# A change to a kernel

A Trainium2 kernel in Tile for eight cores. Each change is traced through the code before it is run; then its result is given, and at the end why.

## The reference

~~~python
import numpy as np
import jax
import jax.numpy as jnp
def _softmax(x, axis=-1):
    return jax.nn.softmax(x, axis=axis)
def _gelu(x):
    return jax.nn.gelu(x, approximate=True)
def _silu(x):
    return jax.nn.silu(x)
def _sigmoid(x):
    return jax.nn.sigmoid(x)
def _layernorm(x, axis=-1, eps=1e-05):
    m = jnp.mean(x, axis=axis, keepdims=True)
    v = jnp.var(x, axis=axis, keepdims=True)
    return (x - m) / jnp.sqrt(v + eps)
def _scatter_add(tgt, idx, src, axis=0):
    return tgt.at[idx].add(src)
def _segment_sum(src, seg, n):
    return jax.ops.segment_sum(src, seg, n)
kernel_name = 'mk_recurrent_d1_jaxref_r4_894da2'
def setup_float32(seed: int=0):
    np.random.seed(seed)
    _w = jnp.asarray
    def _L0_attn_setup():
        import jax, jax.numpy as jnp
        import numpy as np
        HIDDEN = 512
        KEY = 512
        EPS = 1e-05
        key = jax.random.key(0)
        k1, k2, k3 = jax.random.split(key, 3)
        B, S = (4, 512)
        x = jax.random.normal(k1, (B, S, HIDDEN), dtype=jnp.float32)
        bq = 1.0 / np.sqrt(HIDDEN)
        qkv = jax.random.uniform(k2, (HIDDEN, KEY * 3), minval=-bq, maxval=bq, dtype=jnp.float32)
        bo = 1.0 / np.sqrt(KEY)
        o_proj = jax.random.uniform(k3, (KEY, HIDDEN), minval=-bo, maxval=bo, dtype=jnp.float32)
        gamma = jnp.ones((HIDDEN,), dtype=jnp.float32)
        beta = jnp.zeros((HIDDEN,), dtype=jnp.float32)
        return {'x': x, 'qkv': qkv, 'o_proj': o_proj, 'gamma': gamma, 'beta': beta}
    _L0_attn_in = _L0_attn_setup()
    def _L0_ffn_setup():
        import jax, jax.numpy as jnp
        import numpy as np
        from jax import lax
        E = 8
        K = 2
        D = 512
        H = 352
        NS = 2
        B, T = (2, 512)
        EPS = 1e-20
        HS = H * NS
        def _silu(v):
            return v * jax.nn.sigmoid(v)
        key = jax.random.key(0)
        ks = jax.random.split(key, 8)
        s = 0.02
        return {'x': jax.random.normal(ks[0], (B, T, D), jnp.float32), 'router_w': jax.random.normal(ks[1], (E, D), jnp.float32) * 0.006, 'wg': jax.random.normal(ks[2], (E, D, H), jnp.float32) * s, 'wu': jax.random.normal(ks[3], (E, D, H), jnp.float32) * s, 'wd': jax.random.normal(ks[4], (E, H, D), jnp.float32) * s, 'sg': jax.random.normal(ks[5], (D, HS), jnp.float32) * s, 'su': jax.random.normal(ks[6], (D, HS), jnp.float32) * s, 'sd': jax.random.normal(ks[7], (HS, D), jnp.float32) * s}
    _L0_ffn_in = _L0_ffn_setup()
    _d = {'L0_attn_x': _L0_attn_in['x'], 'L0_attn_qkv': _L0_attn_in['qkv'], 'L0_attn_o_proj': _L0_attn_in['o_proj'], 'L0_attn_gamma': _L0_attn_in['gamma'], 'L0_attn_beta': _L0_attn_in['beta'], 'L0_ffn_router_w': _L0_ffn_in['router_w'], 'L0_ffn_wg': _L0_ffn_in['wg'], 'L0_ffn_wu': _L0_ffn_in['wu'], 'L0_ffn_wd': _L0_ffn_in['wd'], 'L0_ffn_sg': _L0_ffn_in['sg'], 'L0_ffn_su': _L0_ffn_in['su'], 'L0_ffn_sd': _L0_ffn_in['sd']}
    _x0 = _d['L0_attn_x']
    _d['L0_attn_x'] = jax.random.normal(jax.random.fold_in(jax.random.key(0), 1), (4, 1024, 512), dtype=_x0.dtype)
    del _x0
    return _d
def reference_float32(L0_attn_x, L0_attn_qkv, L0_attn_o_proj, L0_attn_gamma, L0_attn_beta, L0_ffn_router_w, L0_ffn_wg, L0_ffn_wu, L0_ffn_wd, L0_ffn_sg, L0_ffn_su, L0_ffn_sd):
    def _L0_attn_ref(x, qkv, o_proj, gamma, beta):
        import jax, jax.numpy as jnp
        import numpy as np
        HIDDEN = 512
        KEY = 512
        EPS = 1e-05
        residual = x
        mu = jnp.mean(x, axis=-1, keepdims=True)
        var = jnp.mean((x - mu) ** 2, axis=-1, keepdims=True)
        x_norm = (x - mu) / jnp.sqrt(var + EPS) * gamma + beta
        q = x_norm @ qkv[:, :KEY]
        k = x_norm @ qkv[:, KEY:2 * KEY]
        v = x_norm @ qkv[:, 2 * KEY:]
        scale = 1.0 / jnp.sqrt(jnp.float32(KEY))
        scores = jnp.einsum('bsk,btk->bst', q, k) * scale
        S_len = x.shape[1]
        causal = jnp.tril(jnp.ones((S_len, S_len), dtype=bool))
        scores = jnp.where(causal[None], scores, -jnp.inf)
        attn = jax.nn.softmax(scores, axis=-1)
        out = attn @ v
        out = out @ o_proj
        return out + residual
    def _L0_ffn_ref(x, router_w, wg, wu, wd, sg, su, sd):
        import jax, jax.numpy as jnp
        import numpy as np
        from jax import lax
        E = 8
        K = 2
        D = 512
        H = 352
        NS = 2
        B, T = (2, 512)
        EPS = 1e-20
        HS = H * NS
        def _silu(v):
            return v * jax.nn.sigmoid(v)
        b, t, d = x.shape
        xf = x.reshape(b * t, d)
        n = xf.shape[0]
        gates = jax.nn.softmax(xf @ router_w.T, axis=-1)
        topv, topi = lax.top_k(gates, K)
        masked = jnp.zeros_like(gates).at[jnp.arange(n)[:, None], topi].set(topv)
        masked = masked / (masked.sum(axis=-1, keepdims=True) + EPS)
        def step(acc, p):
            wg_e, wu_e, wd_e, g_e = p
            y = _silu(xf @ wg_e) * (xf @ wu_e) @ wd_e
            return (acc + y * g_e[:, None], None)
        routed, _ = lax.scan(step, jnp.zeros_like(xf), (wg, wu, wd, masked.T))
        shared = _silu(xf @ sg) * (xf @ su) @ sd
        return (routed + shared).reshape(b, t, d)
    x = L0_attn_x
    xn = _layernorm(x, axis=-1)
    s = _L0_attn_ref(xn, L0_attn_qkv, L0_attn_o_proj, L0_attn_gamma, L0_attn_beta)
    g = _silu(_L0_ffn_ref(xn, L0_ffn_router_w, L0_ffn_wg, L0_ffn_wu, L0_ffn_wd, L0_ffn_sg, L0_ffn_su, L0_ffn_sd))
    x = x + s * g
    return x
_drawn_inputs = setup_float32
def setup_float32(seed=0):
    import zlib
    import numpy as np
    out = dict(_drawn_inputs(seed))
    spreads = {'L0_attn_gamma': (1.0, 0.6), 'L0_attn_beta': (0.0, 0.8)}
    factors = {'L0_attn_qkv': 8.0,
     'L0_attn_o_proj': 8.0,
     'L0_ffn_router_w': 4.543,
     'L0_ffn_wg': 3.986,
     'L0_ffn_wu': 3.902,
     'L0_ffn_wd': 3.905}
    for name, (base, spread) in spreads.items():
        noise = np.random.default_rng([zlib.crc32(name.encode()), seed]).standard_normal(out[name].shape)
        drawn = base * np.exp(spread * noise) if base else spread * noise
        out[name] = jnp.asarray(drawn.astype(out[name].dtype))
    for name, factor in factors.items():
        out[name] = (out[name] * factor).astype(out[name].dtype)
    return out
def setup_inputs():
    return {k: jnp.asarray(v).astype(jnp.bfloat16) for k, v in setup_float32(0).items()}
def reference(**inputs):
    out = reference_float32(**{k: v.astype(jnp.float32) for k, v in inputs.items()})
    return jax.tree.map(lambda v: v.astype(jnp.bfloat16), out)
~~~

## The kernel

This version passes the check below. Lines that stand in the diff are not repeated here, as marked.

~~~python
import numpy as np
import concourse.bass as bass
import concourse.tile as tile
from concourse import mybir
from concourse.libnrt import (
    PhysicalAddress,
    get_dma_mask_from_physical,
    logical_to_physical_core_id,
)
from concourse.masks import make_identity
BF = mybir.dt.bfloat16
FH = mybir.dt.float16
F32 = mybir.dt.float32
ALU = mybir.AluOpType
ACT = mybir.ActivationFunctionType
PSUM = bass.MemoryType.PSUM
P = 128
D = 512
KT = 4
E = 8
H = 352
HS = 704
NJ = 4
EPS = 1e-5
NEG = -1e30
SCALE = 1.0 / float(np.sqrt(512.0))
HT = [(0, 128), (128, 128), (256, 96)]
C = 176
# ... lines 29 to 34 stand in the diff
def kernel(tc, ins, outs):
    nc = tc.nc
    x = ins["L0_attn_x"]
    qkv = ins["L0_attn_qkv"]
    out = outs[0]
    pid = nc.sync.partition_id()
    half = nc.sync.snap(pid % 2)
    half2 = nc.sync.snap(1 - half)
# ... lines 43 to 55 stand in the diff
        x_oth = cp.tile([P, NJ, D], BF, name="x_oth")
# ... lines 57 to 64 stand in the diff
        sd = cp.tile([P, 6, D], BF, name="sd", tag="L2")
# ... lines 66 to 72 stand in the diff
        hsel = cp.tile([P, 1], F32, name="hsel")
        nc.sync.dma_start(out=hsel[:], in_=hsel_tab[bass.ds(half, 1)].rearrange("o p c -> (o p) c"))
        gam = cp.tile([P, KT], BF, name="gam")
        bet = cp.tile([P, KT], BF, name="bet")
        with nc.allow_non_contiguous_dma(reason="tiny"):
            nc.sync.dma_start(out=gam[:], in_=ins["L0_attn_gamma"].rearrange("(k p) -> p k", p=P))
            nc.sync.dma_start(out=bet[:], in_=ins["L0_attn_beta"].rearrange("(k p) -> p k", p=P))
        wqkv = cp.tile([P, KT, 3 * D], BF, name="wqkv")
        nc.sync.dma_start(out=wqkv[:], in_=qkv.rearrange("(k p) h -> p k h", p=P))
        wg, wu, wd = [], [], []
        for e in range(E):
            g_ = cp.tile([P, KT, H], BF, name="wg_", tag="wg", bufs=3)
            u_ = cp.tile([P, KT, H], BF, name="wu_", tag="wu", bufs=3)
            d_ = cp.tile([P, 3, D], BF, name="wd_", tag="wd", bufs=3)
            wg.append(g_); wu.append(u_); wd.append(d_)
        def load_expert(e):
            nc.sync.dma_start(out=wg[e][:], in_=ins["L0_ffn_wg"][e].rearrange("(k p) h -> p k h", p=P))
            nc.sync.dma_start(out=wu[e][:], in_=ins["L0_ffn_wu"][e].rearrange("(k p) h -> p k h", p=P))
            nc.sync.dma_start(out=wd[e][:, 0:2, :], in_=ins["L0_ffn_wd"][e, 0:256, :].rearrange("(k p) h -> p k h", p=P))
            nc.sync.dma_start(out=wd[e][0:96, 2, :], in_=ins["L0_ffn_wd"][e, 256:352, :])
        for e in range(3):
            load_expert(e)
        idb = cp.tile([P, P], BF, name="idb")
        make_identity(nc, idb[:])
        idh = cp.tile([P, P], FH, name="idh")
        nc.vector.tensor_copy(idh[:], idb[:])
        mhalf = cp.tile([P, NJ], F32, name="mhalf")
        nc.gpsimd.memset(mhalf[:], -0.5)
        tri = cp.tile([P, P], BF, name="tri")
        nc.gpsimd.memset(tri[:], 1.0)
        nc.gpsimd.affine_select(
            out=tri[:], in_=tri[:], compare_op=ALU.is_gt, fill=0.0,
            base=0, pattern=[[1, P]], channel_multiplier=-1,
        )
        ones = cp.tile([P, P], BF, name="ones")
        nc.gpsimd.memset(ones[:], 1.0)
        ioe_i = cp.tile([P, E], mybir.dt.int32, name="ioe_i")
        nc.gpsimd.iota(ioe_i[:], pattern=[[1, E]], base=0, channel_multiplier=0)
        ioe = cp.tile([P, E], F32, name="ioe")
# ... lines 112 to 118 stand in the diff
            ve = cp.tile([P, NJ], F32, name=f"ve{which}")
            r1 = cp.tile([P, NJ], F32, name=f"r1{which}")
            for j in range(NJ):
                st = wp.tile([P, 6], F32, name="st")
                nc.vector.bn_stats(st[:], xt(j))
                nc.vector.bn_aggr(mv[:, j, :], st[:])
                nc.vector.tensor_scalar(out=ve[:, j : j + 1], in0=mv[:, j, 1:2], scalar1=EPS, scalar2=None, op0=ALU.add)
                nc.gpsimd.tensor_tensor(out=r1[:, j : j + 1], in0=ve[:, j : j + 1], in1=mhalf[:, j : j + 1], op=ALU.pow)
                if which == 0:
                    nc.vector.tensor_scalar(
                        out=xn[:, j, :], in0=xt(j), scalar1=mv[:, j, 0:1], scalar2=r1[:, j : j + 1],
                        op0=ALU.subtract, op1=ALU.mult)
            return mv, r1
        def second(xt, which, mv, r1):
            r2 = cp.tile([P, NJ], F32, name=f"r2{which}")
            v2 = cp.tile([P, NJ], F32, name=f"v2{which}")
            nc.vector.tensor_tensor(out=v2[:], in0=r1[:], in1=r1[:], op=ALU.mult)
            nc.vector.tensor_tensor(out=v2[:], in0=v2[:], in1=mv[:, :, 1], op=ALU.mult)
            nc.vector.tensor_scalar(out=v2[:], in0=v2[:], scalar1=EPS, scalar2=None, op0=ALU.add)
            nc.gpsimd.tensor_tensor(out=r2[:], in0=v2[:], in1=mhalf[:], op=ALU.pow)
            nc.vector.tensor_tensor(out=r2[:], in0=r2[:], in1=r1[:], op=ALU.mult)
            for j in range(NJ):
                nc.vector.tensor_scalar(
                    out=xh[:, 2 * j + which, :], in0=xt(j), scalar1=mv[:, j, 0:1], scalar2=r2[:, j : j + 1],
                    op0=ALU.subtract, op1=ALU.mult)
        def transp(dst, src, ident, dt, eng):
            pt = ps1.tile([P, KT, P], dt, name="pt", tag="mm")
            for k in range(KT):
                nc.tensor.transpose(pt[:, k, :], src[:, k * P : (k + 1) * P], ident)
            if eng == "v":
                nc.vector.tensor_copy(dst, pt[:])
            else:
                nc.scalar.copy(dst, pt[:])
        rwT = cp.tile([P, KT, E], BF, name="rwT")
        pw = ps1.tile([P, KT, E], BF, name="pw", tag="mm")
        for k in range(KT):
            nc.tensor.transpose(pw[:, k, :], rw_sb[:, k * P : (k + 1) * P], idb[0:E, 0:E])
        nc.vector.tensor_copy(rwT[:], pw[:])
        xrT = cp.tile([P, KT, NJ * P], BF, name="xrT", tag="a4")
        for j in range(NJ):
            transp(xrT[:, :, j * P : (j + 1) * P], x_own[j], idb[:], BF, "s")
        plg = ps1.tile([P, NJ + 1, E], F32, name="plg", tag="mm")
        for j in range(NJ):
            for k in range(KT):
                nc.tensor.matmul(plg[:, j, :], lhsT=xrT[:, k, j * P : (j + 1) * P], rhs=rwT[:, k, :],
                                 start=(k == 0), stop=(k == KT - 1))
        for k in range(KT):
            nc.tensor.matmul(plg[:, NJ, :], lhsT=ones[:], rhs=rwT[:, k, :], start=(k == 0), stop=(k == KT - 1))
        own = lambda j: x_own[j][:]
        mv0, r10 = stats(own, 0)
        xnT = cp.tile([P, KT, NJ * P], FH, name="xnT", tag="b4")
# ... lines 170 to 186 stand in the diff
        oh = cp.tile([P, 2, NJ, E], F32, name="oh")
        nc.vector.tensor_tensor(
            out=oh[:].rearrange("p s j e -> p (s j) e"),
            in0=idf[:].rearrange("p s j -> p (s j)").unsqueeze(2).broadcast_to([P, 2 * NJ, E]),
            in1=ioe[:].unsqueeze(1).broadcast_to([P, 2 * NJ, E]), op=ALU.is_equal)
        mm_ = cp.tile([P, NJ, E], BF, name="mm_")
        nc.vector.tensor_tensor(out=mm_[:], in0=oh[:, 0], in1=oh[:, 1], op=ALU.add)
        prk = ps1.tile([P, NJ, E], F32, name="prk", tag="mm")
        nc.tensor.matmul(prk[:], lhsT=tri[:], rhs=mm_[:], start=True, stop=False)
        for j in range(NJ - 1):
            nc.tensor.matmul(prk[:, j + 1 :, :], lhsT=ones[:],
                             rhs=mm_[:, j : j + 1, :].broadcast_to([P, NJ - 1 - j, E]),
                             start=False, stop=(j == NJ - 2))
        ovf = cp.tile([P, NJ, E], F32, name="ovf")
        nc.vector.tensor_scalar(out=ovf[:], in0=prk[:], scalar1=float(C), scalar2=BIG, op0=ALU.is_ge, op1=ALU.mult)
        nc.vector.tensor_tensor(out=ovf[:], in0=ovf[:], in1=prk[:], op=ALU.add)
        nc.vector.tensor_tensor(out=ovf[:], in0=ovf[:], in1=ioc[:].unsqueeze(1).broadcast_to([P, NJ, E]), op=ALU.add)
        for s in range(2):
            nc.vector.tensor_tensor(out=oh[:, s], in0=oh[:, s], in1=ovf[:], op=ALU.mult)
        sf = cp.tile([P, 2, NJ], F32, name="sf")
# ... lines 207 to 252 stand in the diff
        second(oth, 1, mv1, r11)
        gamf = cp.tile([P, KT], F32, name="gamf")
        betf = cp.tile([P, KT], F32, name="betf")
        nc.vector.tensor_copy(gamf[:], gam[:])
        nc.vector.tensor_copy(betf[:], bet[:])
        mask = cp.tile([P, 2 * P], BF, name="mask")
        nc.gpsimd.memset(mask[:], 0.0)
        nc.gpsimd.affine_select(
            out=mask[:, 0:P], in_=mask[:, 0:P], compare_op=ALU.is_ge, fill=NEG,
            base=0, pattern=[[-1, P]], channel_multiplier=1,
        )
        nc.vector.tensor_scalar(out=mask[:, P:], in0=mask[:, P:], scalar1=hsel[:], scalar2=None, op0=ALU.add)
        xhT = cp.tile([P, KT, 2 * NJ * P], FH, name="xhT")
        for t in range(2 * NJ):
            transp(xhT[:, :, t * P : (t + 1) * P], xh[:, t, :], idh[:], FH, "v" if t % 2 else "s")
        wkT = cp.tile([P, KT, D], BF, name="wkT", tag="a4")
        for t in range(KT):
            transp(wkT[:, :, t * P : (t + 1) * P], wqkv[:, t, D : 2 * D], idb[:], BF, "s")
        xg = cp.tile([P, KT, NJ * P], FH, name="xg")
        xho = xhT[:].rearrange("p k (j s q) -> p k j s q", s=2, q=P)
        for k in range(KT):
            nc.vector.tensor_scalar(out=xg[:, k, :].rearrange("p (j q) -> p j q", q=P), in0=xho[:, k, :, 0, :],
                                    scalar1=gamf[:, k : k + 1], scalar2=betf[:, k : k + 1], op0=ALU.mult, op1=ALU.add)
        qT = cp.tile([P, KT, NJ * P], FH, name="qT", tag="b4")
        q2 = cp.tile([P, KT, NJ * P], FH, name="q2")
        for t in range(KT):
            pq = ps1.tile([P, D], F32, name="pq", tag="mm")
            for k in range(KT):
                nc.tensor.matmul(pq[:], lhsT=wqkv[:, k, t * P : (t + 1) * P], rhs=xg[:, k, :], start=(k == 0), stop=(k == KT - 1))
            nc.scalar.activation(qT[:, t, :], pq[:], ACT.Copy, scale=SCALE)
        for t in range(KT):
            pq = ps1.tile([P, D], F32, name="pq", tag="mm")
# ... lines 285 to 416 stand in the diff
~~~

## The check

Each version is built for the chip and then run in the instruction-level simulator with its race detector on. The run must end, and the outputs must be finite and agree with the reference within bounds. A version can fail by a data race, a semaphore race, a deadlock, NaN or inf, wrong values, a read of memory that it has not written, or a refusal by the build. The simulator fills memory that was never written with NaN and refuses most reads of bytes that still belong to an earlier tile. Tile gives a tile its slot at its first write; tiles of one tag take their slots in the order in which the code first writes them, while other ready work may be reordered; a deadlock over slots is found when the kernel is built.

## Change 1, to the kernel above

~~~diff
--- before.py
+++ after.py
@@ -29,6 +29,7 @@
 NS = C * E
 NT = NS // 128
 BIG = 65536.0
+DX = D + 2 * E
 ST = [(i * 128, min(128, HS - i * 128)) for i in range(6)]
 def input_shard_spec():
     return {"L0_attn_x": (("core_a", "core_b"), None, None)}
@@ -43,13 +44,12 @@
     hsel_tab = nc.inline_tensor(
         np.stack([np.full((P, 1), NEG, np.float32), np.zeros((P, 1), np.float32)])
     )
-    xd = nc.dram_tensor("xd_slots", [NS, D], FH)
+    xd = nc.dram_tensor("xd_slots", [NS, DX], FH)
     yd = nc.dram_tensor("yd_slots", [NS, D], BF)
     with (
         tc.sbuf_pool(name="const", bufs=1) as cp,
         tc.sbuf_pool(name="work", bufs=2) as wp,
-        tc.tile_pool(name="ps2", bufs=2, space=PSUM) as ps2,
-        tc.tile_pool(name="ps1", bufs=4, space=PSUM) as ps1,
+        tc.tile_pool(name="ps1", bufs=8, space=PSUM) as ps1,
     ):
         xv = x[0].rearrange("(j h p) d -> h p j d", j=NJ, h=2, p=P)
         x_own = [cp.tile([P, D], BF, name=f"x_own{j}") for j in range(NJ)]
@@ -57,8 +57,8 @@
         for j in range(NJ):
             nc.sync.dma_start(out=x_own[j][:], in_=xv[bass.ds(half, 1), :, j, :].rearrange("o p d -> (o p) d"))
         rw_sb = cp.tile([E, D], BF, name="rw_sb")
-        nc.sync.dma_start(out=rw_sb[:], in_=ins["L0_ffn_router_w"][:, :])
-        zt = cp.tile([P, D], FH, name="zt")
+        nc.scalar.dma_start(out=rw_sb[:], in_=ins["L0_ffn_router_w"][:, :])
+        zt = cp.tile([P, DX], FH, name="zt")
         nc.vector.memset(zt[:], 0.0)
         sg = cp.tile([P, KT, HS], BF, name="sg", tag="L0")
         su = cp.tile([P, KT, HS], BF, name="su", tag="L1")
@@ -66,7 +66,7 @@
         nc.sync.dma_start(out=sg[:], in_=ins["L0_ffn_sg"].rearrange("(k p) h -> p k h", p=P))
         nc.sync.dma_start(out=su[:], in_=ins["L0_ffn_su"].rearrange("(k p) h -> p k h", p=P))
         zero = nc.sync.dma_start(out=xd.ap().rearrange("(t p) d -> p t d", p=P),
-                                 in_=zt[:].unsqueeze(1).broadcast_to([P, NT, D]))
+                                 in_=zt[:].unsqueeze(1).broadcast_to([P, NT, DX]))
         nc.sync.dma_start(out=sd[:, 0:5, :], in_=ins["L0_ffn_sd"][0:640, :].rearrange("(k p) h -> p k h", p=P))
         nc.sync.dma_start(out=sd[0:64, 5, :], in_=ins["L0_ffn_sd"][640:704, :])
         nc.sync.dma_start(out=x_oth[:], in_=xv[bass.ds(half2, 1)].rearrange("o p j d -> (o p) j d"))
@@ -112,7 +112,9 @@
         ioc = cp.tile([P, E], F32, name="ioc")
         nc.vector.tensor_copy(ioe[:], ioe_i[:])
         nc.vector.tensor_scalar(out=ioc[:], in0=ioe[:], scalar1=float(C), scalar2=None, op0=ALU.mult)
-        xn = cp.tile([P, NJ, D], FH, name="xn")
+        xs = cp.tile([P, NJ, DX], FH, name="xs")
+        xn = xs[:, :, 0:D]
+        gates = xs[:, :, D:].bitcast(F32)
         xh = cp.tile([P, 2 * NJ, D], FH, name="xh")
         def stats(xt, which):
             mv = cp.tile([P, NJ, 2], F32, name=f"mv{which}")
@@ -170,17 +172,20 @@
         for j in range(NJ):
             transp(xnT[:, :, j * P : (j + 1) * P], xn[:, j, :], idh[:], FH, "s")
         sumw = cp.tile([P, E], F32, name="sumw")
-        nc.vector.tensor_copy(sumw[:], plg[:, NJ, :])
+        nc.scalar.copy(sumw[:], plg[:, NJ, :])
         lg = cp.tile([P, NJ, E], F32, name="lg")
+        lg2 = cp.tile([P, NJ, E], F32, name="lg2")
         nmr = cp.tile([P, NJ], F32, name="nmr")
+        SH = [P, NJ, E]
         nc.vector.scalar_tensor_tensor(out=nmr[:], in0=mv0[:, :, 0], scalar=-1.0, in1=r10[:], op0=ALU.mult, op1=ALU.mult)
+        nc.vector.tensor_tensor(out=lg[:], in0=plg[:, 0:NJ, :], in1=r10[:].unsqueeze(2).broadcast_to(SH), op=ALU.mult)
+        nc.vector.tensor_tensor(out=lg2[:], in0=sumw[:].unsqueeze(1).broadcast_to(SH), in1=nmr[:].unsqueeze(2).broadcast_to(SH), op=ALU.mult)
+        nc.vector.tensor_tensor(out=lg[:], in0=lg[:], in1=lg2[:], op=ALU.add)
         top = cp.tile([P, NJ, 8], F32, name="top")
         idx = cp.tile([P, NJ, 8], mybir.dt.uint32, name="idx")
         for j in range(NJ):
-            nc.vector.tensor_scalar(out=lg[:, j, :], in0=plg[:, j, :], scalar1=r10[:, j : j + 1], scalar2=None, op0=ALU.mult)
-            nc.vector.scalar_tensor_tensor(out=lg[:, j, :], in0=sumw[:], scalar=nmr[:, j : j + 1], in1=lg[:, j, :],
-                                           op0=ALU.mult, op1=ALU.add)
             nc.vector.max(top[:, j, :], lg[:, j, :])
+        for j in range(NJ):
             nc.vector.max_index(idx[:, j, :], top[:, j, :], lg[:, j, :])
         idf = cp.tile([P, 2, NJ], F32, name="idf")
         nc.vector.tensor_copy(idf[:].rearrange("p s j -> p j s"), idx[:, :, 0:2])
@@ -207,46 +212,51 @@
         nc.vector.tensor_reduce(out=sf[:], in_=oh[:], axis=mybir.AxisListType.X, op=ALU.add)
         slot = cp.tile([P, 2, NJ], mybir.dt.int32, name="slot")
         nc.vector.tensor_copy(slot[:], sf[:])
+        ssum = cp.tile([P, NJ], F32, name="ssum")
+        ex = cp.tile([P, NJ, E], F32, name="ex")
+        ev = cp.tile([P, NJ, E], F32, name="ev")
+        den = cp.tile([P, NJ], F32, name="den")
+        nc.vector.tensor_tensor(out=ev[:], in0=lg[:], in1=top[:, :, 0:1].broadcast_to(SH), op=ALU.subtract)
+        nc.scalar.activation(ex[:], ev[:], ACT.Exp)
+        nc.vector.tensor_reduce(out=ssum[:], in_=ex[:], axis=mybir.AxisListType.X, op=ALU.add)
+        nc.vector.tensor_tensor(out=ex[:], in0=ex[:], in1=mm_[:], op=ALU.mult)
+        nc.vector.tensor_reduce(out=den[:], in_=ex[:], axis=mybir.AxisListType.X, op=ALU.add)
+        nc.vector.scalar_tensor_tensor(out=den[:], in0=ssum[:], scalar=1e-20, in1=den[:], op0=ALU.mult, op1=ALU.add)
+        nc.vector.reciprocal(den[:], den[:])
+        nc.vector.tensor_scalar(out=den[:], in0=den[:], scalar1=0.5, scalar2=None, op0=ALU.mult)
+        nc.vector.tensor_tensor(out=gates, in0=ex[:], in1=den[:].unsqueeze(2).broadcast_to(SH), op=ALU.mult)
         scat = []
         for j in range(NJ):
             for s in range(2):
                 d = nc.gpsimd.indirect_dma_start(
                     out=xd.ap(), out_offset=bass.IndirectOffsetOnAxis(ap=slot[:, s, j : j + 1], axis=0),
-                    in_=xn[:, j, :], in_offset=None, bounds_check=NS - 1, oob_is_err=False)
+                    in_=xs[:, j, :], in_offset=None, bounds_check=NS - 1, oob_is_err=False)
                 for o in scat:
                     tc.declare_no_dep(d.ins, o.ins, reason="slots are distinct")
                 scat.append(d)
-        negm = cp.tile([P, NJ], F32, name="negm")
-        ssum = cp.tile([P, NJ], F32, name="ssum")
-        ex = cp.tile([P, NJ, E], F32, name="ex")
-        gt = cp.tile([P, 2, NJ], F32, name="gt")
-        den = cp.tile([P, NJ], F32, name="den")
-        nc.vector.tensor_scalar(out=negm[:], in0=top[:, :, 0], scalar1=-1.0, scalar2=None, op0=ALU.mult)
-        for j in range(NJ):
-            nc.scalar.activation(ex[:, j, :], lg[:, j, :], ACT.Exp, bias=negm[:, j : j + 1], accum_out=ssum[:, j : j + 1])
-            nc.scalar.activation(gt[:, 1, j : j + 1], top[:, j, 1:2], ACT.Exp, bias=negm[:, j : j + 1])
-        nc.vector.tensor_scalar(out=den[:], in0=ssum[:], scalar1=1e-20, scalar2=1.0, op0=ALU.mult, op1=ALU.add)
-        nc.vector.tensor_tensor(out=den[:], in0=den[:], in1=gt[:, 1, :], op=ALU.add)
-        nc.vector.tensor_scalar(out=den[:], in0=den[:], scalar1=2.0, scalar2=None, op0=ALU.mult)
-        nc.vector.reciprocal(gt[:, 0, :], den[:])
-        nc.vector.tensor_tensor(out=gt[:, 1, :], in0=gt[:, 1, :], in1=gt[:, 0, :], op=ALU.mult)
-        acc = cp.tile([P, NJ, D], F32, name="acc")
+        acc = cp.tile([P, NJ, D], BF, name="acc")
         hS = cp.tile([P, 6, NJ * P], BF, name="hS", tag="L3")
         for i, (o, n) in enumerate(ST):
-            gu = ps2.tile([P, 2, D], F32, name="gu", tag="big")
+            gu = [ps1.tile([P, D], F32, name="gu", tag="mm") for _ in range(2)]
             for s, w in ((0, sg), (1, su)):
                 for k in range(KT):
-                    nc.tensor.matmul(gu[0:n, s, :], lhsT=w[:, k, o : o + n], rhs=xnT[:, k, :],
+                    nc.tensor.matmul(gu[s][0:n, :], lhsT=w[:, k, o : o + n], rhs=xnT[:, k, :],
                                      start=(k == 0), stop=(k == KT - 1))
             sl = wp.tile([P, D], BF, name="sl")
-            nc.scalar.activation(sl[0:n, :], gu[0:n, 0, :], ACT.Silu)
-            nc.vector.tensor_tensor(out=hS[0:n, i, :], in0=sl[0:n, :], in1=gu[0:n, 1, :], op=ALU.mult)
+            nc.scalar.activation(sl[0:n, :], gu[0][0:n, :], ACT.Silu)
+            nc.vector.tensor_tensor(out=hS[0:n, i, :], in0=sl[0:n, :], in1=gu[1][0:n, :], op=ALU.mult)
         for j in range(NJ):
             py = ps1.tile([P, D], F32, name="py", tag="mm")
             for i, (o, n) in enumerate(ST):
                 nc.tensor.matmul(py[:], lhsT=hS[0:n, i, j * P : (j + 1) * P], rhs=sd[0:n, i, :],
                                  start=(i == 0), stop=(i == len(ST) - 1))
             nc.scalar.activation(acc[:, j, :], py[:], ACT.Copy, scale=0.5)
+        land = [cp.tile([P, 7, D], BF, name=f"land{j}", tag=f"L{j}") for j in range(NJ)]
+        for j in range(NJ):
+            nc.gpsimd.memset(land[j][:], 0.0)
+        yg = [cp.tile([P, 2, D], BF, name=f"yg{j}") for j in range(NJ)]
+        for j in range(NJ):
+            nc.gpsimd.memset(yg[j][:], 0.0)
         oth = lambda j: x_oth[:, j, :]
         mv1, r11 = stats(oth, 1)
         second(own, 0, mv0, r10)
@@ -285,132 +295,170 @@
             for k in range(KT):
                 nc.tensor.matmul(pq[:], lhsT=wkT[:, k, t * P : (t + 1) * P], rhs=qT[:, k, :], start=(k == 0), stop=(k == KT - 1))
             nc.vector.tensor_scalar(out=q2[:, t, :], in0=pq[:], scalar1=gamf[:, t : t + 1], scalar2=None, op0=ALU.mult)
-        xe = [cp.tile([P, D], FH, name="xe", tag="xe", bufs=6) for t in range(NT)]
-        xeT = cp.tile([P, KT, NS], FH, name="xeT")
-        for t in range(NT):
-            nc.sync.dma_start(out=xe[t][:], in_=xd.ap()[t * P : (t + 1) * P, :])
+        CH = C // 2
+        xe = [cp.tile([P, 2, DX], FH, name="xe", tag="xe", bufs=3) for e in range(E)]
+        ge = [cp.tile([P, 2], F32, name=f"ge{e}") for e in range(E)]
+        xeT = [cp.tile([P, KT, C], FH, name="xeT", tag="xeT", bufs=4) for e in range(E)]
+        for e in range(E):
+            nc.sync.dma_start(out=xe[e][0:CH], in_=xd.ap()[e * C : (e + 1) * C, :].rearrange("(s p) d -> p s d", s=2))
         for e in range(3, E):
             load_expert(e)
         wo = cp.tile([P, KT, D], BF, name="wo")
         nc.sync.dma_start(out=wo[:], in_=ins["L0_attn_o_proj"].rearrange("(k p) h -> p k h", p=P))
-        for t in range(NT):
-            transp(xeT[:, :, t * P : (t + 1) * P], xe[t], idh[:], FH, "v" if t % 2 else "s")
-        CH = C // 2
-        for e in range(E):
+        def xpose(e):
+            for s in range(2):
+                pt = ps1.tile([P, KT, CH], FH, name="pte", tag="mm")
+                for k in range(KT):
+                    nc.tensor.transpose(pt[:, k, :], xe[e][0:CH, s, k * P : (k + 1) * P], idh[0:CH, 0:CH])
+                if s == 0:
+                    nc.vector.tensor_copy(xeT[e][:, :, 0:CH], pt[:])
+                else:
+                    nc.scalar.copy(xeT[e][:, :, CH:C], pt[:])
+            nc.vector.tensor_copy(ge[e][0:CH, :], xe[e][0:CH, :, D + 2 * e : D + 2 * e + 2].bitcast(F32).rearrange("p s o -> p (s o)"))
+        def expert(e):
             hT = wp.tile([P, 3, C], BF, name="hT")
             for i, (o, n) in enumerate(HT):
                 gu = ps1.tile([P, 2, C], F32, name="gue", tag="mm")
                 for s, w in ((0, wg[e]), (1, wu[e])):
                     for k in range(KT):
-                        nc.tensor.matmul(gu[0:n, s, :], lhsT=w[:, k, o : o + n], rhs=xeT[:, k, e * C : (e + 1) * C],
+                        nc.tensor.matmul(gu[0:n, s, :], lhsT=w[:, k, o : o + n], rhs=xeT[e][:, k, :],
                                          start=(k == 0), stop=(k == KT - 1))
                 sl = wp.tile([P, C], BF, name="sle")
                 nc.scalar.activation(sl[0:n, :], gu[0:n, 0, :], ACT.Silu)
                 nc.vector.tensor_tensor(out=hT[0:n, i, :], in0=sl[0:n, :], in1=gu[0:n, 1, :], op=ALU.mult)
             ys = wp.tile([P, 2, D], BF, name="ys")
-            py = ps2.tile([P, 2, D], F32, name="pye", tag="big")
             for s in range(2):
+                py = ps1.tile([P, D], F32, name="pye", tag="mm")
                 for i, (o, n) in enumerate(HT):
-                    nc.tensor.matmul(py[0:CH, s, :], lhsT=hT[0:n, i, s * CH : (s + 1) * CH], rhs=wd[e][0:n, i, :],
+                    nc.tensor.matmul(py[0:CH, :], lhsT=hT[0:n, i, s * CH : (s + 1) * CH], rhs=wd[e][0:n, i, :],
                                      start=(i == 0), stop=(i == 2))
-            nc.vector.tensor_copy(ys[0:CH, 0, :], py[0:CH, 0, :])
-            nc.scalar.copy(ys[0:CH, 1, :], py[0:CH, 1, :])
+                if s == 0:
+                    nc.vector.tensor_scalar(out=ys[0:CH, s, :], in0=py[0:CH, :], scalar1=ge[e][0:CH, s : s + 1], scalar2=None, op0=ALU.mult)
+                else:
+                    nc.scalar.activation(ys[0:CH, s, :], py[0:CH, :], ACT.Copy, scale=ge[e][0:CH, s : s + 1])
             nc.sync.dma_start(out=yd.ap()[e * C : (e + 1) * C, :].rearrange("(s p) d -> p s d", s=2), in_=ys[0:CH, :, :])
-        gg = [None] * NJ
-        uu = [None] * NJ
-        land = [cp.tile([P, 7, D], BF, name=f"land{j}", tag=f"L{j}") for j in range(NJ)]
-        for j in range(NJ):
-            nc.gpsimd.memset(land[j][:], 0.0)
-        for j in reversed(range(NJ)):
-            yg = cp.tile([P, 2, D], BF, name="yg", bufs=2)
-            nc.vector.memset(yg[:], 0.0)
-            for s in range(2):
-                nc.gpsimd.indirect_dma_start(
-                    out=yg[:, s, :], out_offset=None, in_=yd.ap(),
-                    in_offset=bass.IndirectOffsetOnAxis(ap=slot[:, s, j : j + 1], axis=0),
-                    bounds_check=NS - 1, oob_is_err=False)
-            for s in range(2):
-                nc.vector.scalar_tensor_tensor(out=acc[:, j, :], in0=yg[:, s, :], scalar=gt[:, s, j : j + 1],
-                                               in1=acc[:, j, :], op0=ALU.mult, op1=ALU.add)
-            th = wp.tile([P, D], FH, name="th")
-            nc.scalar.activation(th[:], acc[:, j, :], ACT.Tanh)
-            gg[j] = cp.tile([P, D], FH, name=f"gg{j}")
-            nc.vector.scalar_tensor_tensor(out=gg[j][:], in0=th[:], scalar=1.0, in1=acc[:, j, :], op0=ALU.add, op1=ALU.mult)
-            uu[j] = cp.tile([P, D], FH, name=f"uu{j}")
-            nc.vector.tensor_tensor(out=uu[j][:], in0=gg[j][:], in1=xn[:, j, :], op=ALU.mult)
-            nc.vector.tensor_tensor(out=uu[j][:], in0=uu[j][:], in1=x_own[j][:], op=ALU.add)
-        fins = [None] * NJ
-        for j in reversed(range(NJ)):
+        A = [dict() for _ in range(NJ)]
+        def scores(j):
             W = 256 * (j + 1)
-            sc = ps2.tile([P, 2 * D], F32, name="sc", tag="big")
+            a = A[j]
+            a["sc"] = []
             for c0 in range(0, W, D):
                 n = min(D, W - c0)
+                sc = ps1.tile([P, D], F32, name="sc", tag="mm")
+                a["sc"].append((sc, c0, n))
                 last = c0 + n == W
                 for k in range(KT):
-                    nc.tensor.matmul(sc[:, c0 : c0 + n], lhsT=q2[:, k, j * P : (j + 1) * P], rhs=xhT[:, k, c0 : c0 + n],
+                    nc.tensor.matmul(sc[:, 0:n], lhsT=q2[:, k, j * P : (j + 1) * P], rhs=xhT[:, k, c0 : c0 + n],
                                      start=(k == 0), stop=(k == KT - 1))
                     if last and k == 0:
-                        nc.tensor.matmul(sc[:, W - 256 : W], lhsT=idb[:], rhs=mask[:], start=False, stop=False)
-            nmx = wp.tile([P, 1], F32, name="nmx")
-            nc.vector.tensor_reduce(out=nmx[:], in_=sc[:, 0:W], axis=mybir.AxisListType.X, op=ALU.max, negate=True)
+                        nc.tensor.matmul(sc[:, n - 256 : n], lhsT=idb[:], rhs=mask[:], start=False, stop=False)
+        def softmax(j):
+            a = A[j]
+            W = 256 * (j + 1)
+            m = len(a["sc"])
+            nm = wp.tile([P, 2], F32, name="nm")
+            l = wp.tile([P, 2], F32, name="l")
             pr = wp.tile([P, 8 * P], FH, name="pr")
-            l = wp.tile([P, 1], F32, name="l")
-            nc.scalar.activation(pr[:, 0:W], sc[:, 0:W], ACT.Exp, bias=nmx[:], accum_out=l[:])
-            nc.vector.reciprocal(l[:], l[:])
-            nc.vector.tensor_scalar(out=pr[:, 0:W], in0=pr[:, 0:W], scalar1=l[:], scalar2=None, op0=ALU.mult)
+            for i, (sc, c0, n) in enumerate(a["sc"]):
+                nc.vector.tensor_reduce(out=nm[:, i : i + 1], in_=sc[:, 0:n], axis=mybir.AxisListType.X, op=ALU.max, negate=True)
+            if m == 2:
+                nc.vector.tensor_tensor(out=nm[:, 0:1], in0=nm[:, 0:1], in1=nm[:, 1:2], op=ALU.min)
+            for i, (sc, c0, n) in enumerate(a["sc"]):
+                nc.scalar.activation(pr[:, c0 : c0 + n], sc[:, 0:n], ACT.Exp, bias=nm[:, 0:1], accum_out=l[:, i : i + 1])
+            if m == 2:
+                nc.vector.tensor_tensor(out=l[:, 0:1], in0=l[:, 0:1], in1=l[:, 1:2], op=ALU.add)
+            nc.vector.reciprocal(l[:, 0:1], l[:, 0:1])
+            nc.vector.tensor_scalar(out=pr[:, 0:W], in0=pr[:, 0:W], scalar1=l[:, 0:1], scalar2=None, op0=ALU.mult)
+            a["pr"] = pr
+        def ptrans(j):
+            a = A[j]
+            W = 256 * (j + 1)
             pT = ps1.tile([P, 8 * P], FH, name="pT", tag="mm")
+            for t in range(2 * (j + 1)):
+                nc.tensor.transpose(pT[:, t * P : (t + 1) * P], a["pr"][:, t * P : (t + 1) * P], idh[:])
+            a["pTs"] = wp.tile([P, 8 * P], FH, name="pTs")
+            nc.scalar.copy(a["pTs"][:, 0:W], pT[:, 0:W])
+        def context(j):
+            a = A[j]
             nb = 2 * (j + 1)
-            for t in range(nb):
-                nc.tensor.transpose(pT[:, t * P : (t + 1) * P], pr[:, t * P : (t + 1) * P], idh[:])
-            pTs = wp.tile([P, 8 * P], FH, name="pTs")
-            nc.vector.tensor_copy(pTs[:, 0:W], pT[:, 0:W])
             pc = ps1.tile([P, KT, P], F32, name="pc", tag="mm")
+            a["ctx"] = wp.tile([P, KT, P], FH, name="ctx")
             for k in range(KT):
                 for t in range(nb):
-                    nc.tensor.matmul(pc[:, k, :], lhsT=xh[:, t, k * P : (k + 1) * P], rhs=pTs[:, t * P : (t + 1) * P],
+                    nc.tensor.matmul(pc[:, k, :], lhsT=xh[:, t, k * P : (k + 1) * P], rhs=a["pTs"][:, t * P : (t + 1) * P],
                                      start=(t == 0), stop=(t == nb - 1))
-            ctx = wp.tile([P, KT, P], FH, name="ctx")
-            for k in range(KT):
-                nc.vector.tensor_scalar(out=ctx[:, k, :], in0=pc[:, k, :], scalar1=gamf[:, k : k + 1], scalar2=betf[:, k : k + 1],
+            for k in range(KT):
+                nc.vector.tensor_scalar(out=a["ctx"][:, k, :], in0=pc[:, k, :], scalar1=gamf[:, k : k + 1], scalar2=betf[:, k : k + 1],
                                         op0=ALU.mult, op1=ALU.add)
+        def vproj(j):
+            a = A[j]
             pv = ps1.tile([P, KT, P], F32, name="pv", tag="mm")
             for t in range(KT):
                 for k in range(KT):
-                    nc.tensor.matmul(pv[:, t, :], lhsT=wqkv[:, k, 2 * D + t * P : 2 * D + (t + 1) * P], rhs=ctx[:, k, :],
+                    nc.tensor.matmul(pv[:, t, :], lhsT=wqkv[:, k, 2 * D + t * P : 2 * D + (t + 1) * P], rhs=a["ctx"][:, k, :],
                                      start=(k == 0), stop=(k == KT - 1))
-            cv = wp.tile([P, KT, P], BF, name="cv")
-            nc.scalar.copy(cv[:], pv[:])
+            a["cv"] = wp.tile([P, KT, P], BF, name="cv")
+            nc.scalar.copy(a["cv"][:], pv[:])
+        fins = [cp.tile([P, D], BF, name=f"fin{j}") for j in range(NJ)]
+        gg = [cp.tile([P, D], FH, name=f"gg{j}") for j in range(NJ)]
+        uu = [cp.tile([P, D], FH, name=f"uu{j}") for j in range(NJ)]
+        def oproj(j):
+            a = A[j]
             po = ps1.tile([P, D], F32, name="po", tag="mm")
             for k in range(KT):
-                nc.tensor.matmul(po[:], lhsT=cv[:, k, :], rhs=wo[:, k, :], start=(k == 0), stop=(k == KT - 1))
+                nc.tensor.matmul(po[:], lhsT=a["cv"][:, k, :], rhs=wo[:, k, :], start=(k == 0), stop=(k == KT - 1))
             s_ = wp.tile([P, D], FH, name="s_")
             nc.vector.tensor_tensor(out=s_[:], in0=po[:], in1=gg[j][:], op=ALU.mult)
-            fins[j] = cp.tile([P, D], BF, name=f"fin{j}")
             nc.vector.tensor_tensor(out=fins[j][:], in0=s_[:], in1=uu[j][:], op=ALU.add)
+        def gather(j):
+            for s in range(2):
+                nc.gpsimd.indirect_dma_start(
+                    out=yg[j][:, s, :], out_offset=None, in_=yd.ap(),
+                    in_offset=bass.IndirectOffsetOnAxis(ap=slot[:, s, j : j + 1], axis=0),
+                    bounds_check=NS - 1, oob_is_err=False)
+        def combine(j):
+            for s in range(2):
+                nc.vector.tensor_tensor(out=acc[:, j, :], in0=yg[j][:, s, :], in1=acc[:, j, :], op=ALU.add)
+            th = wp.tile([P, D], FH, name="th")
+            nc.scalar.activation(th[:], acc[:, j, :], ACT.Tanh)
+            nc.vector.scalar_tensor_tensor(out=gg[j][:], in0=th[:], scalar=1.0, in1=acc[:, j, :], op0=ALU.add, op1=ALU.mult)
+            nc.vector.tensor_tensor(out=uu[j][:], in0=gg[j][:], in1=xn[:, j, :], op=ALU.mult)
+            nc.vector.tensor_tensor(out=uu[j][:], in0=uu[j][:], in1=x_own[j][:], op=ALU.add)
+        xpose(0)
+        for e in range(E):
+            if e + 1 < E:
+                xpose(e + 1)
+            expert(e)
+        for j in (3, 2, 1, 0):
+            gather(j)
         ov = out.rearrange("b (j h p) d -> j p b h d", j=NJ, h=2, p=P)
+        scores(3); softmax(3); scores(2); softmax(2)
+        ptrans(3); scores(1); context(3); combine(3); softmax(1); ptrans(2)
+        vproj(3); context(2); oproj(3)
+        combine(2); scores(0); softmax(0); vproj(2); ptrans(1); context(1); oproj(2)
+        combine(1); ptrans(0); vproj(1); context(0); oproj(1)
+        combine(0); vproj(0); oproj(0)
         with tc.collective(replica_groups=[list(range(8))], shared_outs=[t[:] for t in land], sems=NJ) as cc:
-            for arm in tc.SwitchCoreId([mybir.EngineType.Pool]):
-                me = arm.logical % 8
-                if me == 0:
-                    cc.wait_entry_barrier(synchronizes=[t[:] for t in land])
-                    for j in reversed(range(NJ)):
-                        m0 = get_dma_mask_from_physical(arm.pa.phys, arm.pa.phys)
+            for j in reversed(range(NJ)):
+                for arm in tc.SwitchCoreId([mybir.EngineType.Pool]):
+                    me = arm.logical % 8
+                    if me == 0:
+                        if j == NJ - 1:
+                            cc.wait_entry_barrier(synchronizes=[t[:] for t in land])
                         tot = 0
                         for r in range(1, 8):
                             sp = logical_to_physical_core_id(arm.logical + r, arm.node_id_4, trn_type="TRN2")
                             tot += bin(get_dma_mask_from_physical(sp, arm.pa.phys)).count("1")
                         cc.wait_inc(cc.sems[j], tot, acquire=[land[j][:]])
-                else:
-                    dst = logical_to_physical_core_id(arm.logical - me, arm.node_id_4, trn_type="TRN2")
-                    pa = PhysicalAddress.from_phys(dst, node_id=arm.node_id_4)
-                    for j in reversed(range(NJ)):
+                    else:
+                        dst = logical_to_physical_core_id(arm.logical - me, arm.node_id_4, trn_type="TRN2")
+                        pa = PhysicalAddress.from_phys(dst, node_id=arm.node_id_4)
                         cc.remote_dma(
                             land[j][:, me - 1, :], fins[j][:], remote_sem=cc.sems[j],
                             pid=pa.pnc, routing_id=pa.rid,
                             dma_engine_mask=get_dma_mask_from_physical(arm.pa.phys, dst),
                         )
-        for j in reversed(range(NJ)):
-            nc.sync.dma_start(out=ov[j][:, 0, 0, :], in_=fins[j][:])
-            nc.sync.dma_start(out=ov[j][:, 0, 1, :], in_=land[j][:, 0, :])
-            for b in range(1, 4):
-                nc.sync.dma_start(out=ov[j][:, b, :, :], in_=land[j][:, 2 * b - 1 : 2 * b + 1, :])
+                nc.sync.dma_start(out=ov[j][:, 0, 0, :], in_=fins[j][:])
+                nc.sync.dma_start(out=ov[j][:, 0, 1, :], in_=land[j][:, 0, :])
+                for b in range(1, 4):
+                    nc.sync.dma_start(out=ov[j][:, b, :, :], in_=land[j][:, 2 * b - 1 : 2 * b + 1, :])
~~~

### Trace

1. Hunks in order.
 - `DX = D + 2 * E` = 528; `xd` rows grow from 512 to 528 fp16.
 - Pools `ps2` (2 slots) and `ps1` (4) become `ps1` with 8 slots; every PSUM tile takes tag `mm`.
 - `rw_sb` is loaded from the scalar queue; `zt` and the zero fill widen to DX.
 - `xn` becomes a view of `xs` [128,4,528]; `gates` is its last 16 columns as F32.
 - Router logits become whole-tile operations; `max` and `max_index` use separate loops.
 - Gates are computed before the scatter and travel with each row; `acc` becomes BF.
 - Shared `gu` becomes two one-bank tiles; the `land` and `yg` memsets move up, the `yg` ones to Pool.
 - `xe`, `xeT`, `ge` become per expert, with 3, 4 and 1 slots; expert output is scaled by its gate.
 - Attention is split into functions and interleaved; `combine` adds unscaled.
 - The collective gets one `SwitchCoreId` per j, with output DMAs between.

2. PSUM size. A bank is 2 KiB per partition. `sc` and `py` are 512 F32 = 2048 bytes; `pT` is 1024 fp16 = 2048; `gue` is 2·176·4 = 1408; `pte` is 4·88·2 = 704. Each fits one bank, and 8 slots use all 8 banks.

3. Gate layout. An `xs` row is 1056 bytes and the gate field starts at byte 1024, so the F32 view has row step 264, offset 256 and shape [128,4,8]. Alignment is 4 bytes. Expert e reads fp16 columns 512+2e and 513+2e: e=0 gives F32 word 256, e=4 word 260, e=7 word 263, the last of the row. The index matches `gates[..., e]`.

4. Who writes the scattered bytes? `stats(own, 0)` writes columns 0..511 for each j, and `out=gates` writes 512..527. Both precede `in_=xs[:, j, :]`, and both are views of one tile, so Tile orders them. Unfilled slots of `xd` come from the widened `zt`, giving zero rows and gate 0. Could low halves of F32 gates look like fp16 NaN? Some will, but only DMAs move them in that dtype; transposes stop at column 511 and the `ge` copy reads F32.

5. Gate values. `ex` = exp(lg − top0), `ssum` its sum; masked by `mm_`, the second reduction is 1 + g1. `den` = ssum·1e-20 + (1+g1), inverted and halved. The old code doubled the same denominator before inversion, so each gate is unchanged. `mm_` still holds the one-hot sum, because only `oh` is multiplied by `ovf` afterwards. Overflowed choices are dropped by `bounds_check` at scatter and gather, leaving the `yg` memset zeros.

6. Logits. `plg*r10 + sumw*nmr` has the same terms. Only one VectorE input is in PSUM at a time; `sumw` comes off by ScalarE from the same bank, which Tile serializes by bank. Closed.

7. Expert reads. For e=0 rows 0..175 are loaded as [88,2,528]; e=3 takes 528..703; e=7 takes 1232..1407, ending at NS=1408. Transposing [88,128] with an 88×88 identity gives [128,88] at offsets k·176 bytes, in even runs on 4-byte boundaries, as the Trainium skill's page on PSUM asks of 2-byte transposes. The two copies fill columns 0..87 and 88..175.

8. Is the `ge` copy legal? `xe[...].bitcast(F32)` is [88,2,1] with step 264 on s; `"p s o -> p (s o)"` merges a size-1 dim, so a single step of 264 describes it exactly. A builder that insists on dense merging could object; no printed line shows that. As a scale, `ge[e][0:CH, s:s+1]` is a [88,1] F32 pointer, which ACTIVATE takes by the Trainium skill's ScalarE page.

9. Slots of `xe`, `xeT`. `xe[3]` waits for `xpose(0)`, `xe[7]` for `xpose(4)`. Order is xpose 0, 1, expert 0, xpose 2, expert 1, xpose 3, expert 2, xpose 4, expert 3. `xeT[4]` waits for expert 0, earlier. Before xpose 4 only experts 0..2 need weights, loaded at the start. Does `load_expert(5)` need expert 2, whose `ys` needs the store of `ys[0]`, written later in code on sync? That store is ready after expert 0 and is no first write of a slotted tile, so it may be scheduled ahead of the blocked load. `load_expert(7)` then follows expert 4. No cycle follows.

10. Work slots, two each. `pr`: third taker is `softmax(1)`, after `ptrans(3)`; fourth `softmax(0)`, after `ptrans(2)`. `pTs`: `ptrans(1)` comes after `context(3)`, `ptrans(0)` after `context(2)`. `ctx`: `context(1)` after `vproj(3)`, `context(0)` after `vproj(2)`. `cv`: `vproj(1)` after `oproj(3)`, `vproj(0)` after `oproj(2)`. PSUM tiles from `scores(3)` to `context(3)`: two `sc` for j=3, two for j=2, `pT`, one `sc` for j=1, `pc`: seven in all, not all live together, under eight. Every reuse has its reader earlier.

11. Scores. j=3: chunks 512, 512, mask at 256..511 of the second. j=2: 512, 256, mask at `sc[:, 0:256]`. j=1: one of 512. j=0: one of 256. The mask matmul follows the start matmul of its own bank, so the bits are set and it adds. `nm` holds negated maxima, so `min` is right; both `l` columns are written before the sum when m is 2, and column 1 is unread when m is 1.

12. `combine(j)` adds two BF rows to BF `acc`; gates were already halved, as was the shared part through `scale=0.5`. Then (1+tanh)·acc is silu of the full sum. Rounding to BF costs some 2^-9 relative per step, modest beside a BF output.

13. `land` takes L0..L3 from `sg`, `su`, `sd`, `hS`. Its memsets stand after the shared FFN's last reads, and nothing the FFN needs follows on Pool. `yg` is memset before `gather`. SBUF shrinks: `acc` −4096, `xeT` −5632, `yg` +4096, the rest a few hundred bytes.

14. Collective. Core 0 meets the entry barrier in the j=3 arm, then waits on `cc.sems[3]`, 2, 1, 0. Senders go in the same j order with separate semaphores. `acquire=[land[j][:]]` precedes the sync read of `land[j]` on core 0. Both consumers of `fins[j]` only read. The collective helper's internals are not printed.

15. Forecast: no failure was reached. The riskiest new access is the F32 gate carried inside fp16 rows, closed by `out=gates` before the scatter and the zeroed `zt`. Residual doubt lies in the size-1 rearrange and the split `SwitchCoreId`.

Verdict before the run: it passes the check (chance of passing: 77 in 100).

### Result

The version produced NaN or inf.

~~~text
concourse.bass_interp.WorkerFailure: Worker process crashed during simulation: 1 (exit code 1), 2 (exit code 1), 3 (exit code 1), 4 (exit code 1), 5 (exit code 1), 6 (exit code 1), 7 (exit code 1), 8 (exit code 1)
Worker 1 raised bass_rust.NonfiniteError: xs_192 has 13 nan elements, 0.019235321969696968%
(The other workers' errors are in this exception's `raised`, and on stderr.)
~~~

## Trying a fix

The message names `xs_192` with 13 NaN in 0.01923532 %, so in 67584 elements: 128·528, exactly one `in_=xs[:, j, :]` of the scatter. `gates = xs[:, :, D:].bitcast(F32)` puts F32 words into an fp16 tile. The low half of a non-zero gate is arbitrary mantissa, and where its five exponent bits are ones and its fraction is not zero it reads as an fp16 NaN. With 256 non-zero gates per j about 8 are expected. Step 4 foresaw such halves but excused DMAs, whose operands are examined too. The `xe` load reads the same bytes in fp16. A repair has to put true fp16 values in the row. One fp16 gate per expert does so in both DMAs; `DX` must shrink to D + E, or columns stay unwritten, and the `ge` copy must convert.

~~~diff
--- before.py
+++ after.py
@@ -30,5 +30,5 @@
 NT = NS // 128
 BIG = 65536.0
-DX = D + 2 * E
+DX = D + E
 ST = [(i * 128, min(128, HS - i * 128)) for i in range(6)]
 def input_shard_spec():
@@ -115,5 +115,5 @@
         xs = cp.tile([P, NJ, DX], FH, name="xs")
         xn = xs[:, :, 0:D]
-        gates = xs[:, :, D:].bitcast(F32)
+        gates = xs[:, :, D:]
         xh = cp.tile([P, 2 * NJ, D], FH, name="xh")
         def stats(xt, which):
@@ -315,5 +315,5 @@
                 else:
                     nc.scalar.copy(xeT[e][:, :, CH:C], pt[:])
-            nc.vector.tensor_copy(ge[e][0:CH, :], xe[e][0:CH, :, D + 2 * e : D + 2 * e + 2].bitcast(F32).rearrange("p s o -> p (s o)"))
+            nc.vector.tensor_copy(ge[e][0:CH, :], xe[e][0:CH, :, D + e])
         def expert(e):
             hT = wp.tile([P, 3, C], BF, name="hT")
~~~

Each row becomes 520 fp16 values, all finite: 512 normalised inputs and 8 gates between 0 and 0.5, so neither the scatter nor the `xe` load meets a NaN. The gate is rounded by about 2^-11 relative, finer than the BF `ys` that it scales. Tiles only shrink, and the integer index follows `mv[:, :, 1]`. What remains is a fault later in the run that the NaN hid, such as a race in the split collective. Chance of passing: 84 in 100.

The patched version passed the check.

The pass confirms that real fp16 gates remove the NaN and that no later fault was hidden; the patched version was not run on a chip. The patch cures the fault, giving up only F32 precision of the carried gate. Its three hunks ran only together. "`DX` must shrink to D + E, or columns stay unwritten" is too strong: at 528, zeroing the 8 spare columns would also serve. "A repair has to put true fp16 values in the row" is too strong as well: F32 gates scattered by their own DMAs into a separate F32 DRAM tensor would never be read as fp16 (not run).

## Why change 1 failed

The deciding rule is that the simulator judges a source by the dtype of the access, even where a DMA only moves the bytes. It is read off the message's element count, which fits only the scatter's fp16 read. Before the change the scatter read `xn`, a tile holding only fp16 values, and the gates stayed in `gt`, an F32 tile that no DMA touched.

On a chip the bytes would be copied unchanged, since the Trainium skill's DMA page makes memcpy the default and `xs` and `xd` are both `FH`, so only the checker objects (not run).

The trace in hindsight. Step 4 reached the place and closed it wrongly. It asked whether the low halves could look like fp16 NaN, answered "Some will", and then wrote "but only DMAs move them in that dtype". It assumed without checking that the simulator tests only compute operands for finite values. Yet the check lists NaN or inf as a failure without limiting it to compute operands, and `in_=xs[:, j, :]` is an access in fp16.

The count was available before the run: two nonzero gates in each of 128 rows, and one low half in 32 with an all-ones exponent, make a NaN in a slice nearly certain.

Step 8 spent its doubt on the size-1 rearrange, and step 15 carried that doubt into the forecast. The failing version was built and reached the simulator with that rearrange in it, so the build did not refuse it. Step 15 also called the gate field closed by write order and by `zt`, which answers who wrote the bytes but not what they mean as fp16.

The failing run stopped before it could test the later steps. The patched version ran to the end and passed with the split `SwitchCoreId` unchanged, so the other doubt of step 15 did not come true in the simulator.

To carry over. When a change packs F32 values into a 2-byte float buffer by a bitcast, check every access under the narrow dtype, plain and indirect DMAs included: this simulator reported the NaN patterns in the low halves although the indirect scatter only moves bytes. The failing run did not get as far as the plain `xe` load, so for plain DMAs the rule is the safe reading and not a result shown here.
